# A change to a kernel

A Trainium2 kernel in raw Bass. Each change is traced through the code before it is run; then its result is given, and at the end why.

## The inputs

From the reference program:

~~~python
kernel_name = 'mk_gps_d2_gnn_r8_4d6335'
~~~

The reference program's inputs, by name, type and shape:

~~~text
x: float32 [1250, 512]
src: int32 [41250]
dst: int32 [41250]
edge_attr_32: float32 [41250, 32]
edge_attr_4: float32 [41250, 4]
L0_gnn_W_pre0: float32 [128, 128]
L0_gnn_b_pre0: float32 [128]
L0_gnn_W_pre1: float32 [128, 128]
L0_gnn_W_nd0: float32 [128, 128]
L0_gnn_b_nd0: float32 [128]
L0_gnn_W_nd1: float32 [128, 128]
L0_gnn_W_g1: float32 [256, 256]
L0_gnn_b_g1: float32 [256]
L0_gnn_W_g2: float32 [256, 256]
L0_gnn_b_g2: float32 [256]
L0_gnn_W_f1: float32 [32, 32]
L0_gnn_W_f2: float32 [32, 512]
L0_gnn_W_s1: float32 [384, 32]
L0_gnn_W_s2: float32 [32, 512]
L0_gnn_W_o0: float32 [128, 128]
L0_gnn_b_o0: float32 [128]
L0_gnn_W_o1: float32 [128, 128]
L0_mix_w_qkv: float32 [512, 1536]
L0_mix_ln_gamma: float32 [512]
L0_mix_ln_beta: float32 [512]
L0_mix_w_out: float32 [512, 512]
L0_mix_b_out: float32 [512]
L0_ffn_gate_w: float32 [64, 512]
L0_ffn_w1: float32 [64, 512, 256]
L0_ffn_w3: float32 [64, 512, 256]
L0_ffn_w2: float32 [64, 256, 512]
L0_ffn_sw1: float32 [512, 512]
L0_ffn_sw3: float32 [512, 512]
L0_ffn_sw2: float32 [512, 512]
L1_gnn_W: float32 [512, 512]
L1_gnn_b: float32 [512]
L1_mix_Wq: float32 [512, 512]
L1_mix_Wk: float32 [512, 512]
L1_mix_Wv: float32 [512, 512]
L1_mix_Wo: float32 [512, 512]
L1_mix_bo: float32 [512]
L1_mix_proj: float32 [266, 64]
L1_ffn_switch_w: float32 [16, 512]
L1_ffn_switch_b: float32 [16]
L1_ffn_expert_w: float32 [16, 512, 512]
L1_ffn_expert_b: float32 [16, 512]
~~~

## The kernel

This version passes the check below. Parts that the changes do not touch are left out, as marked.

~~~python
from contextlib import ExitStack
import concourse.bass as bass
from concourse import mybir
F32 = mybir.dt.float32
BF16 = mybir.dt.bfloat16
F16 = mybir.dt.float16
I32 = mybir.dt.int32
ALU = mybir.AluOpType
ACT = mybir.ActivationFunctionType
AX = mybir.AxisListType
N, D = 1250, 512
P, TILES = 125, 10
KD = D // 128
MUL = 128
# ... lines 15 to 45 left out
def irrep_rows(w):
    return w[0:MUL, :], w[MUL:D, :].rearrange("(u m) c -> u m c", m=3)
def stage_constants(nc, k):
    with ExitStack() as ctx:
        s = Shop(nc, ctx, "const")
        filled, made = s.sem("filled"), s.sem("made")
        with nc.Block() as block:
            @block.gpsimd
            def _(pool):
# ... lines 55 to 58 left out
                pool.iota(k.iota_f[:, :], pattern=[[1, 128]], base=0, channel_multiplier=0,
# ... lines 60 to 70 left out
def stage_norm(nc, k, tag, x_dram, x, xn, xT, irreps, xn_dram=None, residual_dram=None, affine=None):
    with ExitStack() as ctx:
# ... lines 73 to 83 left out
        with nc.Block() as block:
# ... lines 85 to 120 left out
            def _(act):
# ... lines 122 to 125 left out
                for t in range(TILES):
# ... lines 127 to 134 left out
                    act.activation(xT[:, :, t * P:(t + 1) * P],
                                   turn[:, t % 2, 0:KD * P].rearrange("p (c n) -> p c n", c=KD),
                                   ACT.Copy).then_inc(kept, 1)
            @block.tensor
            def _(pe):
                for t in range(TILES):
# ... lines 141 to 143 left out
                    for c in range(KD):
                        if irreps:
                            part = xn[:, t, 0:MUL] if c == 0 else xn[:, t, MUL + c - 1:D:3]
# ... lines 147 to 150 left out
def stage_node_tables(nc, k, w, xT, acc, table_d, table_s):
    with ExitStack() as ctx:
        s = Shop(nc, ctx, "nodes")
        pre0, pre1, nd0, nd1 = (s.sb(n, [128, MUL]) for n in ("pre0", "pre1", "nd0", "nd1"))
        g1, g2 = (s.sb(n, [128, 2, 2 * MUL]) for n in ("g1", "g2"))
# ... lines 156 to 159 left out
        b_nd0 = s.sb("b_nd0", [P, MUL])
# ... lines 161 to 177 left out
        with nc.Block() as block:
# ... lines 179 to 188 left out
            def _(pe):
# ... lines 190 to 216 left out
                for t in range(TILES):
                    cols, out = slice(t * P, (t + 1) * P), turn()
                    for m in range(3):
                        pe.matmul(out[0:P, m * MUL:(m + 1) * MUL], xT[:, 1 + m, cols], pre1[:, :],
# ... lines 221 to 223 left out
                    pe.matmul(out[0:P, 0:MUL], gate[:, 0, cols], nd0[:, :], start=True, stop=True)
                    for m in range(3):
                        last = pe.matmul(out[0:P, (1 + m) * MUL:(2 + m) * MUL], square[:, m, cols], nd1[:, :],
# ... lines 227 to 235 left out
            def _(dve):
# ... lines 237 to 278 left out
                for t in range(TILES):
# ... lines 280 to 283 left out
                    dve.tensor_copy(acc[:, t, MUL:D], bank[0:P, (j + 1) % 3, MUL:D])
                    dve.tensor_tensor(acc[:, t, 0:MUL], bank[0:P, (j + 1) % 3, 0:MUL], b_nd0[:, :],
                                      ALU.add).then_inc(kept, 1)
GROUP = 512
GTILES = GROUP // 128
# ... lines 289 to 292 left out
def stage_edge_places(nc, k, src, dst, meta, slots):
    with ExitStack() as ctx:
# ... lines 295 to 311 left out
        with nc.Block() as block:
# ... lines 313 to 326 left out
            def _(dve):
# ... lines 328 to 371 left out
                for b in range(1, TILES):
                    link(dve.scalar_tensor_tensor(block_f[:, :], k.iota_f[0:1, 0:GROUPS], small[0:1, 2, b:b + 1],
# ... lines 374 to 379 left out
def stage_relu_attention(nc, k, w, xT, attended, attended_dram, meta, slots, records):
    scale = DH ** -0.5
    w_first, w_rest = irrep_rows(w["L0_mix_w_qkv"])
    with ExitStack() as ctx:
# ... lines 384 to 406 left out
        with nc.Block() as block:
# ... lines 408 to 474 left out
            def _(act):
                act.sem_inc(proj_kept, 2)
                act.sem_inc(first_kept, 2)
                for t in range(TILES):
                    act.wait_ge(v_filled, t + 1)
                    act.activation(v[:, t, :], proj[0:P, t % 2, :], ACT.Copy).then_inc(v_kept, 1)
                with act.Fori(0, HEADS // 2) as i:
                    act.wait_ge(out_filled, i * UNITS + 2)
                    for q in range(2):
                        for c in range(CHUNKS):
                            n = q * CHUNKS + c
                            act.wait_ge(proj_filled, i * (2 * CHUNKS) + (n + 1))
                            act.activation(qkT[:, q, c * CH:(c + 1) * CH], proj[:, n % 2, 0:CH],
                                           ACT.Copy).then_inc(proj_kept, 1)
# ... lines 489 to 500 left out
                with dve.Fori(0, HEADS // 2) as i:
                    def take(u):
                        dve.wait_ge(out_filled, i * UNITS + (u + 3))
                        h = i * 128 + DH * (u // 2)
                        dve.tensor_copy(attended[:, 5 * (u % 2):5 * (u % 2) + 5, bass.ds(h, DH)],
                                        outp[0:P, u % 2, 0:5 * DH].rearrange("p (a d) -> p a d", a=5)
                                        ).then_inc(out_kept, 1)
                    for u in range(UNITS):
                        dve.wait_ge(out_filled, i * UNITS + (u + 1))
                        for j in range(TILES):
                            n = u * TILES + j
                            dve.wait_ge(dots_filled, i * DOTS + (n + 1))
                            dve.tensor_scalar(probs[:, u % 2, j, FIRST:HALF], dots[0:P, n % 2, 1, 0:SECOND],
                                              0.0, scale, ALU.max, ALU.mult).then_inc(second_kept, 1)
                        if u >= 1:
                            take(u - 1)
                    take(UNITS - 1)
            @block.gpsimd
            def _(pool):
                pool.memset(pad[:, :, :], 0.0).then_inc(pad_set, 1)
                pool.wait_ge(pad_set, 1)
                pool.memset(pad[:, :, 38], -1.0).then_inc(pad_set, 1)
                pool.wait_ge(pad_set, 2)
                per = GROUPS * GROUP // 128
                places = records.rearrange("(p f) c -> p f c", f=per)
                for q in range(per // 36):
                    pool.dma_start(places[:, q * 36:(q + 1) * 36, :], pad[:, :, :]).then_inc(padded, 16)
                pool.wait_ge(padded, 16 * (per // 36))
                for c in range(ECHUNKS):
                    b, n = c % 2, c // 2
                    if n >= 1:
                        pool.wait_ge(scattered[b], 16 * ECH * n)
                    for out_, in_ in ((rec[:, b, :, :], edges3), (met[:, b, :, :], meta3), (plc[:, b, :], slots2)):
                        pool.dma_start(out_, in_[:, c * ECH:(c + 1) * ECH]).then_inc(edges_in[b], 16)
                    pool.wait_ge(edges_in[b], 48 * (n + 1))
                    pool.tensor_copy(rec[:, b, :, 36:40], met[:, b, :, :]).then_inc(merged, 1)
                    pool.wait_ge(merged, c + 1)
                    for f in range(ECH):
                        pool.indirect_dma_start(out=records, out_offset=bass.IndirectOffsetOnAxis(
                            ap=plc[:, b, f:f + 1], axis=0), in_=rec[:, b, f, :], in_offset=None).then_inc(scattered[b], 16)
                pool.wait_ge(scattered[0], 16 * ECH * ((ECHUNKS + 1) // 2))
                pool.wait_ge(scattered[1], 16 * ECH * (ECHUNKS // 2))
RING = 3
WD, WS = 384 + 32, 4 * MUL + 384
def stage_edges(nc, k, w, table_d, table_s, records, acc, pairs):
    with ExitStack() as ctx:
        s = Shop(nc, ctx, "edge")
        from_drivers = s.sb("from_drivers", [128, 64])
        from_inner = s.sb("from_inner", [128, 64])
        out_w = s.sb("out_w", [128, 2, D])
        rec = s.sb("rec", [128, RING, GTILES, REC])
        ids = s.sb("ids", [128, RING, GTILES, 2], I32)
        at_d = s.sb("at_d", [128, RING, GTILES, WD])
        at_s = s.sb("at_s", [128, RING, GTILES, WS])
        prod = s.sb("prod", [128, 3, MUL])
        half_sum = s.sb("half_sum", [128, MUL])
        inner = s.sb("inner", [128, RING, GTILES, MUL])
        drivers = s.sb("drivers", [128, GTILES, 64])
        driversT = s.sb("driversT", [128, GROUP])
        innerT = s.sb("innerT", [128, GROUP])
        mag = s.sb("mag", [64, GROUP])
        expd = s.sb("expd", [64, GROUP])
        logd = s.sb("logd", [64, GROUP])
        hidden = s.sb("hidden", [128, RING, GROUP])
        wa_sb = s.sb("wa_sb", [128, 2, D])
        ww = s.sb("ww", [128, 2, D])
        s_scaled = s.sb("s_scaled", [128, 2, D])
        dot = s.sb("dot", [128, 2, 3, MUL])
        vec = s.sb("vec", [128, 2, MUL])
        vec_sh = s.sb("vec_sh", [128, 3, MUL])
        last_part = s.sb("last_part", [128, MUL])
        msg = s.sb("msg", [128, 2, D])
        spread = s.sb("spread", [128, 2, P])
        one_d = s.sb("one_d", [128, 2, P], BF16)
        one_s = s.sb("one_s", [128, 2, N], BF16)
        turn = s.ps("turn", [128, 512])
        pre = s.ps("pre", [64, 512])
        wa = s.ps("wa", [128, 512])
        wb = s.ps("wb", [128, 512])
        sums = s.ps("sums", [128, 512])
        joins = s.ps("joins", [128, 3 * 512])
        (w_in, cleared, scaled, rec_free, ids_set, multiplied, added, inner_set, drivers_set, drivers_turned,
         drivers_kept, inner_turned, inner_kept, pre_filled, mag_set, exp_set, log_set, hidden_set, wa_filled,
         wb_filled, wa_kept, prescaled, dotted, ww_set, vec_set, vec_scaled, parts_set, msg_set, one_set, joined,
         gathered_free, sums_filled, sums_kept, acc_set, pool_passed, pe_passed) = (s.sem(n) for n in (
             "w_in", "cleared", "scaled", "rec_free", "ids_set", "multiplied", "added", "inner_set",
             "drivers_set", "drivers_turned", "drivers_kept", "inner_turned", "inner_kept", "pre_filled",
             "mag_set", "exp_set", "log_set", "hidden_set", "wa_filled", "wb_filled", "wa_kept", "prescaled",
             "dotted", "ww_set", "vec_set", "vec_scaled", "parts_set", "msg_set", "one_set", "joined",
             "gathered_free", "sums_filled", "sums_kept", "acc_set", "pool_passed", "pe_passed"))
        rec_in = [s.sem(f"rec_in{r}") for r in range(RING)]
        d_in = [[s.sem(f"d_in{r}{j}") for j in range(GTILES)] for r in range(RING)]
        s_in = [[s.sem(f"s_in{r}{j}") for j in range(GTILES)] for r in range(RING)]
        G = GTILES
        assert GROUPS % RING == 0
        def groups(eng, group):
            group(0, 0, 0, True, False)
            with eng.Fori(0, GROUPS // RING - 1) as i:
                for u in range(RING):
                    group(i * RING + (u + 1), (u + 1) % RING, i + (u + 1) // RING, False, False)
            for g in range(GROUPS - RING + 1, GROUPS):
                group(g, g % RING, g // RING, False, g == LAST)
        def after(r, i):
            return (r + 1) % RING, i + (r + 1) // RING
        LAST = GROUPS - 1
        with nc.Block() as block:
            @block.sync
            def _(sp):
                sp.wait_ge(cleared, 4)
                sp.dma_start(from_drivers[0:32, 0:32], w["L0_gnn_W_f1"]).then_inc(w_in, 16)
                sp.dma_start(out_w[0:32, 0, :], w["L0_gnn_W_f2"]).then_inc(w_in, 16)
                sp.dma_start(out_w[32:64, 1, :], w["L0_gnn_W_s2"]).then_inc(w_in, 16)
                with sp.Fori(0, GROUPS // RING) as i:
                    for r in range(RING):
                        sp.wait_ge(rec_free, i * RING + (r + 1))
                        sp.dma_start(rec[:, r, :, :].rearrange("p j c -> p (j c)"),
                                     records.rearrange("(g p j) c -> g p (j c)", p=128, j=G)[bass.ds(i * RING + r, 1)]
                                     .rearrange("g p c -> (g p) c")).then_inc(rec_in[r], 16)
            @block.gpsimd
            def _(pool):
                def inner_product(g, r, i, j):
                    T = g * G + j
                    pool.wait_ge(d_in[r][j], i * 16 + 16)
                    pool.wait_ge(s_in[r][j], i * 16 + 16)
                    pool.tensor_tensor(prod[:, :, :].rearrange("p m u -> p (m u)"), at_d[:, r, j, 0:384],
                                       at_s[:, r, j, 512:896], ALU.mult).then_inc(multiplied, 1)
                    pool.wait_ge(multiplied, T + 1)
                    pool.tensor_tensor(half_sum[:, :], prod[:, 0, :], prod[:, 1, :], ALU.add).then_inc(added, 1)
                    pool.wait_ge(added, T + 1)
                    pool.tensor_tensor(inner[:, r, j, :], half_sum[:, :], prod[:, 2, :], ALU.add).then_inc(inner_set, 1)
                    pool.wait_ge(inner_set, T + 1)
                with pool.Fori(0, GROUPS // RING) as i:
                    for r in range(RING):
                        g = i * RING + r
                        pool.wait_ge(rec_in[r], i * 16 + 16)
                        pool.wait_ge(gathered_free, g + 1)
                        pool.sem_inc(pool_passed, 1)
                        pool.tensor_copy(ids[:, r, :, :], rec[:, r, :, 36:38]).then_inc(ids_set, 1)
                        pool.wait_ge(ids_set, g + 1)
                        pool.sem_inc(pool_passed, 1)
                        for j in range(G):
                            pool.indirect_dma_start(
                                out=at_d[:, r, j, :], out_offset=None, in_=table_d,
                                in_offset=bass.IndirectOffsetOnAxis(ap=ids[:, r, j, 0:1], axis=0)).then_inc(d_in[r][j], 16)
                            pool.indirect_dma_start(
                                out=at_s[:, r, j, :], out_offset=None, in_=table_s,
                                in_offset=bass.IndirectOffsetOnAxis(ap=ids[:, r, j, 1:2], axis=0)).then_inc(s_in[r][j], 16)
                        for j in range(G):
                            inner_product(g, r, i, j)
            @block.tensor
            def _(pe):
                pe.sem_inc(joined, 2)
                pe.sem_inc(sums_filled, 2)
                pe.wait_ge(w_in, 48)
                pe.wait_ge(scaled, 1)
                pe.wait_ge(cleared, 8)
                def turns(g, r):
                    pe.wait_ge(inner_set, g * G + G)
                    for j in range(G):
                        done = pe.transpose(turn[:, j * 128:(j + 1) * 128], inner[:, r, j, :], k.ident[:, :])
                    done.then_inc(inner_turned, 1)
                    pe.wait_ge(drivers_set, g + 1)
                    pe.sem_inc(pe_passed, 1)
                    for j in range(G):
                        done = pe.transpose(pre[0:64, j * 128:(j + 1) * 128], drivers[:, j, :], k.ident[:, :])
                    done.then_inc(drivers_turned, 1)
                def hidden_products(g):
                    pe.wait_ge(drivers_kept, g + 1)
                    pe.matmul(pre[:, :], from_drivers[:, :], driversT[:, :], start=True, stop=False)
                    pe.wait_ge(inner_kept, g + 1)
                    pe.matmul(pre[:, :], from_inner[:, :], innerT[:, :], start=False, stop=True).then_inc(pre_filled, 1)
                def weights(g, r, j):
                    T, cols = g * G + j, slice(j * 128, (j + 1) * 128)
                    if j == 0:
                        pe.wait_ge(hidden_set, g + 1)
                    pe.wait_ge(wa_kept, T + 1)
                    pe.matmul(wa[:, :], hidden[:, r, cols], out_w[:, 0, :], start=True, stop=True).then_inc(wa_filled, 1)
                    pe.wait_ge(ww_set, T + 1)
                    pe.matmul(wb[:, :], hidden[:, r, cols], out_w[:, 1, :], start=True, stop=True).then_inc(wb_filled, 1)
                def sum_up(g, j):
                    T = g * G + j
                    if j == 0:
                        pe.wait_ge(sums_kept, g + 1)
                    pe.wait_ge(one_set, T + 1)
                    for c in range(0, N, 512):
                        last = pe.matmul(joins[0:P, c:min(c + 512, N)], one_d[:, j % 2, :],
                                         one_s[:, j % 2, c:min(c + 512, N)], start=(j == 0), stop=(j == G - 1))
                    last.then_inc(joined, 1)
                    pe.wait_ge(msg_set, T + 1)
                    pe.matmul(sums[0:P, :], spread[:, j % 2, :], msg[:, j % 2, :], start=(j == 0),
                              stop=(j == G - 1)).then_inc(sums_filled, 1)
                def group(g, r, i, first, last):
                    r2, _ = after(r, i)
                    for j in range(G):
                        if j + 1 < G:
                            weights(g, r, j + 1)
                        elif not last:
                            weights(g + 1, r2, 0)
                        if j == 0 and not last:
                            turns(g + 1, r2)
                        if j == 1 and not last:
                            hidden_products(g + 1)
                        sum_up(g, j)
                turns(0, 0)
                hidden_products(0)
                weights(0, 0, 0)
                groups(pe, group)
            @block.scalar
            def _(act):
                act.preload_act_table_set(EXP_LN)
                act.sem_inc(wa_kept, 1)
                def take_drivers(r, i):
                    act.wait_ge(rec_in[r], i * 16 + 16)
                    act.activation(drivers[:, :, 0:32], rec[:, r, :, 0:32], ACT.Copy)
                    for j in range(G):
                        act.wait_ge(d_in[r][j], i * 16 + 16)
                    act.activation(drivers[:, :, 32:64], at_d[:, r, :, 384:416], ACT.Copy).then_inc(drivers_set, 1)
                def keep_turned(g):
                    act.wait_ge(inner_turned, g + 1)
                    act.activation(innerT[:, :], turn[:, :], ACT.Copy).then_inc(inner_kept, 1)
                    act.wait_ge(drivers_turned, g + 1)
                    act.activation(driversT[0:64, :], pre[:, :], ACT.Copy).then_inc(drivers_kept, 1)
                def soften(g):
                    act.wait_ge(pre_filled, g + 1)
                    act.activation(mag[:, :], pre[:, :], ACT.Abs).then_inc(mag_set, 1)
                    act.wait_ge(mag_set, g + 1)
                    act.activation(expd[:, :], mag[:, :], ACT.Exp, scale=-1.0).then_inc(exp_set, 1)
                    act.wait_ge(exp_set, g + 1)
                    act.activation(logd[:, :], expd[:, :], ACT.Ln, scale=0.5, bias=k.half[0:64, 0:1]).then_inc(log_set, 1)
                def prescale(g, r, i, j):
                    act.wait_ge(s_in[r][j], i * 16 + 16)
                    act.activation(s_scaled[:, j % 2, :], at_s[:, r, j, 0:D], ACT.Copy, scale=rec[:, r, j, 32:33])
                    act.activation(dot[:, j % 2, 0, :], at_s[:, r, j, MUL:2 * MUL], ACT.Copy,
                                   scale=rec[:, r, j, 33:34]).then_inc(prescaled, 1)
# ... lines 735 to 740 stand in the diff
                    last.then_inc(vec_scaled, 1)
                def group(g, r, i, first, last):
                    r2, i2 = after(r, i)
                    for j in range(G):
                        if j == 0 and not last:
                            take_drivers(r2, i2)
                        scale_vectors(g, r, j)
                        if j + 1 < G:
                            prescale(g, r, i, j + 1)
                        elif not last:
                            prescale(g + 1, r2, i2, 0)
                        if j == 0 and not last:
                            keep_turned(g + 1)
                        if j == 1 and not last:
                            soften(g + 1)
                take_drivers(0, 0)
                keep_turned(0)
                soften(0)
                prescale(0, 0, 0, 0)
                groups(act, group)
            @block.vector
            def _(dve):
                for out_, value in ((from_drivers, 0.0), (out_w, 0.0), (from_inner, 0.0), (driversT, 0.0)):
                    dve.memset(out_[:], value).then_inc(cleared, 1)
                dve.memset(hidden[:, :, :], 0.0).then_inc(cleared, 1)
                dve.memset(pairs[:, :, :], 0.0).then_inc(acc_set, 1)
                dve.wait_ge(cleared, 4)
                dve.tensor_copy(from_drivers[32:64, 32:64], k.ident[32:64, 32:64]).then_inc(cleared, 1)
                dve.tensor_copy(from_inner[:, 32:64], k.s1_pair[:, :]).then_inc(cleared, 1)
                dve.wait_ge(w_in, 48)
                dve.tensor_scalar(out_w[32:64, 1, 384:512], out_w[32:64, 1, 384:512], 3.0 ** -0.5, None,
                                  ALU.mult).then_inc(scaled, 1)
                dve.sem_inc(cleared, 1)
                dve.sem_inc(rec_free, RING)
                dve.sem_inc(gathered_free, RING)
                dve.sem_inc(ww_set, 1)
                dve.sem_inc(sums_kept, 1)
                def soften(g, r):
                    dve.wait_ge(log_set, g + 1)
                    dve.scalar_tensor_tensor(hidden[0:64, r, :], pre[:, :], 0.0, logd[:, :], ALU.max,
                                             ALU.add).then_inc(hidden_set, 1)
                def evict(g):
                    block_no = dve.value_load(k.block_of[0:1, bass.ds(g, 1)], min_val=0, max_val=TILES - 1)
                    dve.wait_ge(sums_filled, g * G + (G + 2))
                    dve.wait_ge(acc_set, g + 1)
                    a = acc[:, bass.ds(block_no, 1), :].rearrange("p t c -> p (t c)")
                    q = pairs[:, bass.ds(block_no, 1), :].rearrange("p t c -> p (t c)")
                    dve.tensor_tensor(a, a, sums[0:P, :], ALU.add)
                    dve.tensor_tensor(q, q, joins[0:P, 0:N], ALU.add).then_inc(acc_set, 1)
                    dve.wait_ge(acc_set, g + 2)
                    dve.sem_inc(sums_kept, 1)
                def group(g, r, i, first, last):
                    for j in range(G):
                        T, b, dl = g * G + j, j % 2, rec[:, r, j, 38:39]
                        def dot_on(m):
# ... lines 796 to 819 stand in the diff
                                          ALU.mult)
                        dve.wait_ge(dotted, 2 * T + 2)
# ... lines 822 to 832 stand in the diff
                    dve.sem_inc(rec_free, 1)
                    dve.sem_inc(gathered_free, 1)
                soften(0, 0)
                groups(dve, group)
                evict(LAST)
def stage_irreps_out(nc, k, w, acc, x, x_dram):
    with ExitStack() as ctx:
        s = Shop(nc, ctx, "irout")
        o0, o1 = s.sb("o0", [128, MUL]), s.sb("o1", [128, MUL])
        b_o0 = s.sb("b_o0", [P, MUL])
        accT = s.sb("accT", [128, 2, KD, P])
        turn = s.ps("turn", [128, 2, 512])
        outp = s.ps("outp", [128, 2, 512])
        loaded, turned, kept, filled, added, biased = (
            s.sem(n) for n in ("loaded", "turned", "kept", "filled", "added", "biased"))
        with nc.Block() as block:
            @block.sync
            def _(sp):
                sp.dma_start(x[:, :, :], tiles_of(x_dram)).then_inc(loaded, 16)
                sp.dma_start(o0[:, :], w["L0_gnn_W_o0"]).then_inc(loaded, 16)
                sp.dma_start(o1[:, :], w["L0_gnn_W_o1"]).then_inc(loaded, 16)
                sp.dma_start(b_o0[:, :], row(w["L0_gnn_b_o0"], P)).then_inc(loaded, 16)
            @block.tensor
            def _(pe):
                def turn_tile(t):
                    if t >= 2:
                        pe.wait_ge(kept, t - 1)
                    for c in range(KD):
                        last = pe.transpose(turn[:, t % 2, c * P:(c + 1) * P], acc[:, t, c * 128:(c + 1) * 128],
                                            k.ident[0:P, 0:P])
                    last.then_inc(turned, 1)
                turn_tile(0)
                pe.wait_ge(loaded, 64)
                for t in range(TILES):
                    if t + 1 < TILES:
                        turn_tile(t + 1)
                    pe.wait_ge(kept, t + 1)
                    if t >= 2:
                        pe.wait_ge(added, t - 1)
                    for c in range(KD):
                        last = pe.matmul(outp[0:P, t % 2, c * MUL:(c + 1) * MUL], accT[:, t % 2, c, :],
                                         o0[:, :] if c == 0 else o1[:, :], start=True, stop=True)
                    last.then_inc(filled, 1)
            @block.scalar
            def _(act):
                for t in range(TILES):
                    act.wait_ge(turned, t + 1)
                    if t >= 2:
                        act.wait_ge(filled, t - 1)
                    act.activation(accT[:, t % 2, :, :], turn[:, t % 2, 0:KD * P].rearrange("p (c n) -> p c n", c=KD),
                                   ACT.Copy).then_inc(kept, 1)
            @block.vector
            def _(dve):
                dve.wait_ge(loaded, 64)
                for t in range(TILES):
                    dve.wait_ge(filled, t + 1)
                    dve.tensor_tensor(x[:, t, 0:MUL], x[:, t, 0:MUL], outp[0:P, t % 2, 0:MUL], ALU.add)
                    v = x[:, t, MUL:D].rearrange("p (u m) -> p m u", m=3)
                    dve.tensor_tensor(v, v, outp[0:P, t % 2, MUL:D].rearrange("p (m u) -> p m u", m=3),
                                      ALU.add).then_inc(added, 1)
                dve.wait_ge(added, TILES)
                for t in range(TILES):
                    dve.tensor_tensor(x[:, t, 0:MUL], x[:, t, 0:MUL], b_o0[:, :], ALU.add).then_inc(biased, 1)
                dve.wait_ge(biased, TILES)
def stage_linear(nc, k, tag, aT, weight, bias, x):
    with ExitStack() as ctx:
        s = Shop(nc, ctx, tag)
        wt = s.sb("wt", [128, KD, D])
        b = s.sb("b", [P, D])
        outp = s.ps("outp", [128, 2, 512])
        loaded, filled, added, biased = (s.sem(n) for n in ("loaded", "filled", "added", "biased"))
        with nc.Block() as block:
            @block.sync
            def _(sp):
                sp.dma_start(wt[:, :, :], weight.rearrange("(c p) n -> p c n", p=128)).then_inc(loaded, 16)
                if bias is not None:
                    sp.dma_start(b[:, :], row(bias, P)).then_inc(loaded, 16)
            @block.tensor
            def _(pe):
                pe.wait_ge(loaded, 16 if bias is None else 32)
# ... lines 913 to 978 left out
def stage_route(nc, k, w, xT, slots, weights, weight_rows, token_rows, tokens_dram):
    W = TILES * EXPERTS
    with ExitStack() as ctx:
# ... lines 982 to 989 left out
        before = s.sb("before", [P, TILES + 1, EXPERTS])
# ... lines 991 to 1011 left out
        with nc.Block() as block:
# ... lines 1013 to 1055 left out
            def _(dve):
# ... lines 1057 to 1075 left out
                for t in range(TILES):
                    for q in range(2):
                        last = dve.tensor_scalar(hot[:, q, t, :], k.iota_f[0:P, 0:EXPERTS], best_f[:, t, q:q + 1], None,
                                                 ALU.is_equal)
# ... lines 1080 to 1112 left out
                link(dve.tensor_tensor(compare[:, :, :], k.iota_f[:, 0:STILES].unsqueeze(2).to_broadcast([128, STILES, EXPERTS]),
# ... lines 1114 to 1116 left out
                link(dve.tensor_scalar(of_tile[:, 1, :], k.iota_f[:, 0:STILES], small[:, 1, EXPERTS - 1:EXPERTS],
# ... lines 1118 to 1122 left out
def stage_experts(nc, k, w, weight_rows, token_rows, xn_dram, y_dram):
# ... lines 1124 to 1128 left out
    with ExitStack() as ctx:
# ... lines 1130 to 1154 left out
        with nc.Block() as block:
# ... lines 1156 to 1212 left out
            def _(act):
# ... lines 1214 to 1218 left out
                def hidden(n, b):
                    act.wait_ge(turned, n + 1)
                    act.activation(xgT[:, b, :, :].rearrange("p c n -> p (c n)"), turn[:, b, :],
                                   ACT.Copy).then_inc(turn_kept, 1)
                    act.wait_ge(filled, n + 1)
                    act.activation(e[:, b, :], hid[:, b, 0:HID], ACT.Exp, scale=-1.0).then_inc(exped, 1)
                def step(n, u, i, more, ahead):
# ... lines 1226 to 1229 left out
                    act.activation(y[:, u % 2, :], outp[:, u % 2, :], ACT.Copy).then_inc(y_set, 1)
# ... lines 1231 to 1346 left out
def stage_key_maximum(nc, k, w, xT, v, kT_all, top):
    with ExitStack() as ctx:
# ... lines 1349 to 1359 left out
        with nc.Block() as block:
# ... lines 1361 to 1401 left out
            def _(act):
                for t in range(TILES):
                    act.wait_ge(v_filled, t + 1)
                    act.activation(v[:, t, :, 0:DH], bank[0:P, t % 2, :].rearrange("p (h d) -> p h d", h=HEADS),
                                   ACT.Copy).then_inc(v_kept, 1)
                for p in range(HEADS // 2):
                    for c in range(CHUNKS):
                        n = p * CHUNKS + c
                        act.wait_ge(filled, n + 1)
                        act.activation(kT_all[:, p, c * CH:(c + 1) * CH], bank[:, n % 2, 0:CH], ACT.Copy).then_inc(kept, 1)
# ... lines 1412 to 1425 left out
def stage_random_features(nc, k, w, xT, v, kT_all, top, attended):
    norm = DH ** -0.25
    ratio = FEATURES ** -0.5
    with ExitStack() as ctx:
# ... lines 1430 to 1456 left out
        with nc.Block() as block:
# ... lines 1458 to 1533 left out
            def _(act):
# ... lines 1535 to 1539 left out
                with act.Fori(0, HEADS // 2) as i:
                    act.wait_ge(out_filled, i * (2 * TILES) + 2)
                    for c in range(CHUNKS):
                        act.wait_ge(filled, i * CHUNKS + (c + 1))
                        act.activation(qkT[:, 0, c * CH:(c + 1) * CH], feat[:, c % 2, 0:CH], ACT.Copy).then_inc(kept, 1)
                    act.activation(qkT[:, 1, :], kT_all[:, bass.ds(i, 1), :].rearrange("p o n -> p (o n)"),
                                   ACT.Copy).then_inc(kept, 1)
                    act.wait_ge(kept, i * (CHUNKS + 1) + (CHUNKS + 3))
                    act.activation(square[:, :, :], qkT[:, :, :], ACT.Square).then_inc(squared, 1)
                    def keep_turned(m):
                        act.wait_ge(mapped_used, i * JOBS + ((m // TILES) * 2 * TILES + TILES + m % TILES + 4))
                        act.wait_ge(out_filled, i * (2 * TILES) + (m + 1))
                        for c, (a, b) in enumerate(FCH):
                            last = act.activation(turned_sb[0:b - a, m % 2, c, :], turn[0:b - a, m % 2, c * P:(c + 1) * P],
                                                  ACT.Copy)
                        last.then_inc(turn_kept, 1)
                    for n in range(JOBS):
# ... lines 1557 to 1567 left out
                        if q == 0 and t == 0:
                            act.wait_ge(mapped_used, i * JOBS + (n + 3))
                            for c, (a, b) in enumerate(FCH):
                                last = act.activation(context[0:b - a, h, c, :], turn[0:b - a, 1, c * VW:(c + 1) * VW], ACT.Copy)
# ... lines 1572 to 1624 left out
def stage_switch_route(nc, k, w, xT, gather_slots, share, keep, token_rows, tokens_dram):
    W = TILES * SWITCH
    with ExitStack() as ctx:
# ... lines 1628 to 1636 left out
        before = s.sb("before", [P, TILES, SWITCH])
# ... lines 1638 to 1652 left out
        with nc.Block() as block:
# ... lines 1654 to 1694 left out
            def _(dve):
# ... lines 1696 to 1713 left out
                for t in range(TILES):
                    last = dve.tensor_scalar(hot[:, t, :], k.iota_f[0:P, 0:SWITCH], best_f[:, t:t + 1], None, ALU.is_equal)
# ... lines 1716 to 1736 left out
def stage_switch_experts(nc, k, w, token_rows, xn_dram, y_dram):
    with ExitStack() as ctx:
# ... lines 1739 to 1750 left out
        with nc.Block() as block:
# ... lines 1752 to 1784 left out
            def _(act):
                for e in range(SWITCH):
                    act.wait_ge(turned, e + 1)
                    act.activation(xgT[:, e % 2, :, :].rearrange("p c n -> p (c n)"), turn[:, e % 2, :],
                                   ACT.Copy).then_inc(turn_kept, 1)
# ... lines 1790 to 1833 left out
def program(nc, w, out):
# ... lines 1835 to 1844 left out
    with ExitStack() as whole:
        s = Shop(nc, whole, "k")
        k.ident, k.before, k.ones, k.iota_f = (s.sb(n, [128, 128]) for n in ("ident", "before", "ones", "iota_f"))
# ... lines 1848 to 1864 left out
        with ExitStack() as joined:
            pairs = Shop(nc, joined, "joined").sb("pairs", [P, TILES, N])
# ... lines 1867 to 1918 left out
def turn_again(nc, k, tag, a, aT, x=None, x_dram=None):
    with ExitStack() as ctx:
# ... lines 1921 to 1923 left out
        with nc.Block() as block:
# ... lines 1925 to 1939 left out
            def _(act):
                for t in range(TILES):
                    act.wait_ge(turned, t + 1)
                    act.activation(aT[:, :, t * P:(t + 1) * P],
                                   turn[:, t % 2, 0:KD * P].rearrange("p (c n) -> p c n", c=KD), ACT.Copy).then_inc(kept, 1)
def laid_out(inputs):
    import numpy as _np
    a = {n: _np.asarray(v) for n, v in inputs.items()}
    def columns(v):
        return v.reshape(-1, 128).T
    for n in ("L0_gnn_b_pre0", "L0_gnn_b_g1", "L0_gnn_b_g2", "L0_mix_ln_gamma", "L0_mix_ln_beta"):
        a[n] = columns(a[n])
    for n in ("L0_ffn_gate_w", "L1_gnn_W", "L1_mix_proj", "L1_ffn_switch_w"):
        a[n] = a[n].T
# ... lines 1954 to 1970 left out
~~~

## The check

Each version is built for the chip and then run in the instruction-level simulator with its race detector on. The run must end, and the outputs must be finite and agree with the reference within bounds. A version can fail by a data race, a semaphore race, a deadlock, NaN or inf, wrong values, a read of memory that it has not written, or a refusal by the build. The simulator fills memory that was never written with NaN and refuses most reads of bytes that still belong to an earlier tile. The race detector takes semaphore waits and drains, with what follows from them, as order. Queue order serves between TensorE's matmuls and transposes, except in the row-tile case below; on another engine it does not order a compute instruction's write after an earlier compute instruction's read, whatever the distance. It also counts as data races, when nothing orders them, two engines on one PSUM bank and 32-partition quadrant, reads included; two matmuls from different row tiles of one tiling mode into one bank and quadrant; and two Pool instructions in which different Q7 cores both read or both write the same 16 partitions, the cores being counted from each operand's start partition. A wait on an engine's compute instruction covers its earlier compute instructions. Most reads of SBUF or PSUM bytes last written under another tensor's name are refused, padding included.

## Change 1, to the kernel above

~~~diff
--- before.py
+++ after.py
@@ -735,6 +735,9 @@
                     act.wait_ge(wa_filled, g * G + (j + 1))
                     act.activation(wa_sb[:, j % 2, :], wa[:, :], ACT.Copy).then_inc(wa_kept, 1)
                 def scale_vectors(g, r, j):
+                    act.wait_ge(one_set, g * G + (j + 1))
+                    act.wait_ge(sums_filled, g * G + (j + 1))
+                    act.activation(spread[:, j % 2, :], one_d[:, j % 2, :], ACT.Copy)
                     act.wait_ge(vec_set, g * G + (j + 1))
                     for m in range(3):
                         last = act.activation(vec_sh[:, m, :], vec[:, j % 2, :], ACT.Copy, scale=rec[:, r, j, 33 + m:34 + m])
@@ -796,24 +799,23 @@
                             dve.scalar_tensor_tensor(dot[:, b, m, :], at_s[:, r, j, (1 + m) * MUL:(2 + m) * MUL],
                                                      rec[:, r, j, 33 + m:34 + m], dot[:, b, m - 1, :],
                                                      ALU.mult, ALU.add).then_inc(dotted, 1)
-                        dve.wait_ge(prescaled, T + 1)
-                        dot_on(1)
                         dve.wait_ge(joined, T + 1)
                         dve.tensor_scalar(one_d[:, b, :], k.iota_h[:, 0:P], dl, None, ALU.is_equal)
                         dve.tensor_scalar(one_s[:, b, :], k.iota_h[:, :], rec[:, r, j, 37:38], None,
                                           ALU.is_equal).then_inc(one_set, 1)
-                        dve.wait_ge(dotted, 2 * T + 1)
-                        dot_on(2)
-                        dve.wait_ge(sums_filled, T + 1)
-                        dve.tensor_scalar(spread[:, b, :], k.iota_f[:, 0:P], dl, None, ALU.is_equal)
+                        dve.wait_ge(prescaled, T + 1)
+                        dot_on(1)
                         dve.wait_ge(wa_kept, T + 2)
                         dve.wait_ge(wb_filled, T + 1)
                         dve.tensor_tensor(ww[:, b, :], wb[:, :], wa_sb[:, b, :], ALU.mult).then_inc(ww_set, 1)
                         if j == 0 and not first:
                             evict(g - 1)
+                        dve.wait_ge(dotted, 2 * T + 1)
+                        dot_on(2)
                         dve.wait_ge(ww_set, T + 2)
                         dve.tensor_tensor(vec[:, b, :], ww[:, b, MUL:2 * MUL], at_s[:, r, j, 0:MUL],
                                           ALU.mult).then_inc(vec_set, 1)
+                        dve.wait_ge(sums_filled, T + 1)
                         dve.tensor_tensor(msg[:, b, MUL:D].rearrange("p (m u) -> p m u", m=3),
                                           s_scaled[:, b, MUL:D].rearrange("p (m u) -> p m u", m=3),
                                           ww[:, b, 256:384].unsqueeze(1).to_broadcast([128, 3, MUL]),
@@ -822,11 +824,11 @@
                         dve.tensor_tensor(last_part[:, :], ww[:, b, 384:512], dot[:, b, 2, :], ALU.mult)
                         dve.tensor_tensor(msg[:, b, 0:MUL], ww[:, b, 0:MUL], s_scaled[:, b, 0:MUL],
                                           ALU.mult).then_inc(parts_set, 1)
-                        dve.wait_ge(parts_set, T + 1)
-                        dve.tensor_tensor(msg[:, b, 0:MUL], msg[:, b, 0:MUL], last_part[:, :], ALU.add)
                         dve.wait_ge(vec_scaled, T + 1)
                         dve.tensor_tensor(msg[:, b, MUL:D], msg[:, b, MUL:D], vec_sh[:, :, :].rearrange("p m u -> p (m u)"),
-                                          ALU.add).then_inc(msg_set, 1)
+                                          ALU.add)
+                        dve.wait_ge(parts_set, T + 1)
+                        dve.tensor_tensor(msg[:, b, 0:MUL], msg[:, b, 0:MUL], last_part[:, :], ALU.add).then_inc(msg_set, 1)
                         if j == 2 and not last:
                             soften(g + 1, (r + 1) % RING)
                     dve.wait_ge(msg_set, g * G + G)
~~~

### Trace

1. Hunks in order.
 - Hunk 1: `scale_vectors` on the Scalar engine gains waits on `one_set` and `sums_filled`, then a copy `one_d[:, b, :]` (BF16) to `spread[:, b, :]` (F32).
 - Hunk 2: on the Vector engine, the `joined` wait and `one_d`/`one_s` move ahead of `dot_on(1)`. `dot_on(2)` with its wait moves after `evict`. The `spread` compare goes, and the `sums_filled` wait moves to before the first `msg` write.
 - Hunk 3: the `msg[MUL:D]` add moves ahead of the `parts_set` wait, and `msg_set` moves to the `msg[0:MUL]` add.

2. Is the new copy legal and its value right? Both tiles are [128, 2, P] in SBUF. A 0/1 value converts from BF16 to FP32 exactly, so `spread` keeps the values that the compare gave.

3. Is `one_d` written before the copy reads it? `one_set` at T+1 is on `one_s` of tile T, after `one_d` on the same engine, and the wait covers both. Tile 0 gives `one_set` = 1, and the copy waits for 1.

4. Can the copy overwrite `spread` while TensorE reads it? `sums_filled` starts at 2. For T=0 and 1 the waits for 1 and 2 pass. For T=2 the wait for 3 needs the tile 0 matmul, the last user of slot 0. For T=7 the wait for 8 needs tile 5. The slot is free.

5. Does TensorE see the new `spread`? The copy precedes the `vec_scaled` increment on the Scalar queue. The Vector engine waits `vec_scaled >= T+1` before the instructions that end in `msg_set`, and TensorE waits `msg_set >= T+1`. The chain holds. The same chain puts the copy's read of `one_d` before the Vector write at T+2.

6. Can the new Scalar waits close a cycle? At (g, j=2) the copy needs the matmul of (g, 0). TensorE before it runs `weights(g,1)` and `turns(g+1)`, which need `wa_kept` from an earlier prescale and `drivers_set` from `take_drivers` at j=0, all issued already. At j=3 it needs (g,1), which follows `hidden_products(g+1)`; that needs `keep_turned`, done at j=0. `evict(g-1)` waits for 4g+2, the matmul of tile 4g-1, whose `msg_set` was issued earlier. No cycle appears.

7. Do the `dot` moves keep their order? `dot_on(1)` still follows `prescaled >= T+1`; `dot_on(2)` follows `dotted >= 2T+1`; `last_part` follows `dotted >= 2T+2`. These close.

8. Is the `msg` slot free before its first write? The `sums_filled >= T+1` wait now stands directly before the multiply into `msg[:, b, MUL:D]`, so the tile T-2 matmul has ended.

9. What orders the add on `msg[:, b, MUL:D]` after the multiply that writes it? Before the change, `dve.wait_ge(parts_set, T + 1)` stood ahead of both adds. `parts_set` is on the `msg[0:MUL]` multiply, later in the queue than the `MUL:D` multiply, so it covered both. Now the sequence is: multiply into `MUL:D` (no increment), wait `dotted >= 2T+2`, `last_part`, multiply into `0:MUL` with `parts_set`, wait `vec_scaled >= T+1`, add reading and writing `MUL:D`, and only then the `parts_set` wait.

10. Could one of the remaining waits cover it? At T=0, `dotted >= 2` is met by `dot_on(2)`, issued before the multiply. `vec_scaled >= 1` comes from the Scalar engine after `vec_set >= 1`, and `vec_set` is on the `vec` product, also issued before the multiply. Neither implies that the multiply has completed. At T=5, `dotted >= 12` and `vec_scaled >= 6` have the same roots. The last tile is alike.

11. Does the Vector queue help? The Trainium skill's page "VectorE: DVE Perf Modes" says that the DRAIN does not make a same-engine read-after-write safe, though it also reports that one intervening Vector instruction removes the stale read on silicon. Two intervene here, so the chip may well return right values. The check, however, takes waits and drains as order and, between compute instructions, grants queue order only to TensorE's matmuls and transposes, except in the row-tile case. The pair is a read-after-write and a write-after-write on the same bytes with neither a wait that covers the multiply nor a drain between.

12. The final add: `parts_set >= T+1` covers `last_part` and `msg[0:MUL]`, and `msg_set` covers the `MUL:D` add for TensorE. `last_part` of T+1 is written after the `ww_set >= T+3` wait, whose instruction follows this add. Both are in order.

13. Weighing: steps 2 to 8 and 12 close, and step 9 stays open on every tile from the first. The forecast is a data race on `msg[:, b, MUL:D]` between two Vector instructions, because the wait that covered the multiply now comes after the add. Values would probably be right, so the race detector would be the one to stop it.

Verdict before the run: it fails with a data race (chance of passing: 5 in 100).

### Result

The version failed with a data race.

~~~text
RaceCondition: Single-core race (core 0)
READ(edge_msg) without proper synchronization with prior op WRITE(edge_msg) which is DVE instruction #380, but this READ is only synchronized with DVE instructions through #379.
Prior Instruction I-4379 : DVE TensorTensor wait:S[edge_sums_filled]>=1 out=[dt.float32@edge_msg_set+128:[[1024, 128], [1, 384]]] in=[dt.float32@edge_s_scaled_set+128:[[1024, 128], [1, 384]], dt.float32@edge_ww_set+256:[[1024, 128], [0, 3], [1, 128]]] op=AluOpType.mult 
Current Instruction I-4384 : DVE TensorTensor wait:S[edge_vec_scaled]>=1 out=[dt.float32@edge_msg_set+128:[[1024, 128], [1, 384]]] in=[dt.float32@edge_msg_set+128:[[1024, 128], [1, 384]], dt.float32@edge_vec_sh_set:[[384, 128], [1, 384]]] op=AluOpType.add 
~~~

## Trying a fix

Step 9 found it: I-4379, DVE #380, is the multiply into `msg[:, b, MUL:D]`; I-4384 is its add, synchronized through #379 only, the `vec` product. The moved `parts_set` wait is at fault, so it returns ahead of both adds, whose new order stays.

~~~diff
--- before.py
+++ after.py
@@ -825,8 +825,8 @@
                         dve.tensor_tensor(msg[:, b, 0:MUL], ww[:, b, 0:MUL], s_scaled[:, b, 0:MUL],
                                           ALU.mult).then_inc(parts_set, 1)
+                        dve.wait_ge(parts_set, T + 1)
                         dve.wait_ge(vec_scaled, T + 1)
                         dve.tensor_tensor(msg[:, b, MUL:D], msg[:, b, MUL:D], vec_sh[:, :, :].rearrange("p m u -> p (m u)"),
                                           ALU.add)
-                        dve.wait_ge(parts_set, T + 1)
                         dve.tensor_tensor(msg[:, b, 0:MUL], msg[:, b, 0:MUL], last_part[:, :], ALU.add).then_inc(msg_set, 1)
                         if j == 2 and not last:
~~~

`parts_set >= T+1` comes from the `msg[:, b, 0:MUL]` multiply, later in the queue than the `MUL:D` multiply, so the wait covers both products and `last_part` before either add. Its increment is already issued, so no cycle or count changes. `msg_set` on the last add still covers the other add and, through `vec_scaled`, the `spread` copy. The remaining risk is a hidden fault in the Scalar copy's `one_set` or `sums_filled` waits; the recount of both finds none. Chance of passing: 92 in 100.

The patched version passed the check.

The pass confirms that `parts_set` ahead of both adds closes the race and that no second fault was hidden in the simulator; the patched version was not run on a chip. It cures the fault with a little more order than needed: the `MUL:D` add now also waits for `last_part` and the `0:MUL` multiply, so hunk 3's move of that add ahead of the wait is taken back. The adds' new order and the other hunks stay, none tested alone.

## Why change 1 failed

The deciding rule is the check's: Vector queue order does not count, only waits and drains do. Before the change, the `parts_set` wait ahead of both adds protected the multiply, which carries no increment. The Trainium skill's VectorE perf-modes page calls a same-engine read-after-write unsafe, yet reports that one intervening Vector instruction removed the stale read. Two intervene here, so likely only the checker objects; not run on a chip.

The trace in hindsight. The forecast was right, by the right cause. Step 9 decided it, by naming the cover that `parts_set` had given to both adds, and step 10 excluded the remaining waits.

Recounted: `sums_filled` starts at 2, so the wait for 8 at T=7 needs tile 5; `evict(g-1)` waits for 4g+2, which is tile 4g-1; `dotted` at T=5 is 12.

The patched version keeps the `spread` copy and its waits, which supports the closing of steps 2 to 6 in the simulator. Step 11's remark on right values on silicon stays open, not run.

To carry over. When an instruction on the Vector engine is moved ahead of a semaphore wait, list every earlier access to the same bytes that the wait covered and that conflicts with the moved instruction, including those of instructions that carry no increment of their own. Check that a drain, or a wait still before the moved instruction, orders it after that access: the wait may be on that access's instruction, on a later compute instruction of its engine where the access is a compute instruction's, or on another engine's instruction that was itself ordered after one of these.
